# A change to a kernel

A Trainium2 kernel in raw Bass. Each change is traced through the code before it is run; then its result is given, and at the end why.

## The inputs

The reference program's inputs, by name, type and shape:

~~~text
x: float32 [50000, 128]
src: int32 [12500]
dst: int32 [12500]
edge_attr_128: float32 [12500, 128]
edge_attr_20: float32 [12500, 20]
edge_weight: float32 [12500]
L0_gnn_bn_weight: float32 [128]
L0_gnn_bn_bias: float32 [128]
L0_gnn_bn_mean: float32 [128]
L0_gnn_bn_var: float32 [128]
L0_gnn_t: float32 []
L0_gnn_W1: float32 [128, 256]
L0_gnn_b1: float32 [256]
L0_gnn_ln_weight: float32 [256]
L0_gnn_ln_bias: float32 [256]
L0_gnn_W2: float32 [256, 128]
L0_gnn_b2: float32 [128]
L1_gnn_w1: float32 [128, 128]
L1_gnn_b1: float32 [128]
L1_gnn_w2: float32 [128, 128]
L1_gnn_b2: float32 [128]
L1_gnn_gamma: float32 [128]
L1_gnn_beta: float32 [128]
L2_gnn_W_in2f: float32 [128, 128]
L2_gnn_W_f1: float32 [20, 128]
L2_gnn_b_f1: float32 [128]
L2_gnn_W_f2: float32 [128, 128]
L2_gnn_b_f2: float32 [128]
L2_gnn_W_o1: float32 [128, 128]
L2_gnn_b_o1: float32 [128]
L2_gnn_W_o2: float32 [128, 128]
L2_gnn_b_o2: float32 [128]
L3_gnn_W1l: float32 [128, 128]
L3_gnn_b1l: float32 [128]
L3_gnn_W1r: float32 [128, 128]
L3_gnn_W2l: float32 [128, 128]
L3_gnn_b2l: float32 [128]
L3_gnn_W2r: float32 [128, 128]
~~~

## The kernel

This version passes the check below. Parts that the changes do not touch are left out, as marked.

~~~python
import concourse.bass as bass
import numpy as np
from concourse import mybir
from contextlib import ExitStack
F32, BF16, I32 = mybir.dt.float32, mybir.dt.bfloat16, mybir.dt.int32
# ... lines 6 to 11 stand in the diff
U = 4
EPS = 1e-5
NOWHERE = 100000
# ... lines 15 to 26 left out
    def __init__(self, k, c):
        self.k, self.c = k, c
        self.slot = c % U
# ... lines 30 to 37 left out
def wait(eng, sem, at, per=1, late=0, base=0):
# ... lines 39 to 43 left out
def wait_slot(eng, sems, at, per=16, late=0):
# ... lines 45 to 58 left out
def rows(table, at, base=0):
    ap = table[bass.ds(at.n * G + base, G), :] if not at.fixed() else table[at.n * G + base:at.n * G + base + G, :]
    return ap.rearrange("(p r) d -> p (r d)", p=P)
def move(eng, out, in_, sem):
    eng.dma_start(out[0:SPLIT], in_[0:SPLIT]).then_inc(sem, 16)
    eng.dma_start(out[SPLIT:P], in_[SPLIT:P]).then_inc(sem, 16)
class Kit:
    def __init__(self, nc):
        self.nc, self.taken = nc, []
    def sem(self, name):
        self.taken.append(self.nc.alloc_semaphore(name=name))
        return self.taken[-1]
# ... lines 71 to 76 left out
def sem_list(K, name, n=U):
    return [K.sem(f"{name}{i}") for i in range(n)]
def setup(nc, K, I):
    def keep(name, shape, dt=F32):
        return K.ctx.enter_context(nc.sbuf_tensor(name, shape, dt))
    def sem(name):
        return K.sem(name)
    K.ident = keep("ident", [128, 128])
    K.eps, K.one, K.tiny = keep("eps", [128, 1]), keep("one", [128, 1]), keep("tiny", [128, 1])
    K.bn_sum, K.fold, K.bs, K.bo = keep("bn_sum", [128, 2]), keep("fold", [128, 8]), keep("bs", [128, 1]), keep("bo", [128, 1])
    K.last = keep("last", [P, EG, R])
    K.spc, K.alone = keep("spc", [128, 128]), keep("alone", [128, 128])
    K.ones3 = keep("ones3", [128, 128], BF16)
    K.ones_all = K.ones3
    K.col = {n: i for i, n in enumerate(COLS)}
    K.cols = keep("cols", [128, len(COLS)])
    K.mats = keep("mats", [128, 1920])
    K.W1c, K.W2 = K.mats[:, 0:256], K.mats[:, 256:512].rearrange("p (h n) -> p h n", h=2)
    K.wi = {n: i for i, n in enumerate(WEIGHTS)}
    K.bo2_rows = K.mats[:, 1792:1920]
    K.wf1 = keep("wf1", [RBF, 128])
    K.bias, K.bias_y = keep("bias", [128, 384], BF16), keep("bias_y", [128, 512], BF16)
    K.bias_s, K.bias_u = keep("bias_s", [128, 512], BF16), keep("bias_u", [128, 512], BF16)
    K.twice, K.cm = keep("twice", [128, 128]), keep("cm", [128, 128])
# ... lines 101 to 109 stand in the diff
        def tmp(name, shape, dt=F32):
            return ctx.enter_context(nc.sbuf_tensor(name, shape, dt))
# ... lines 112 to 118 left out
        consts, made, sq, split, wide, slots = sem("consts"), sem("made"), sem("sq"), sem("split"), sem("wide"), sem("slots")
        with nc.Block() as block:
# ... lines 121 to 127 left out
            def _(act):
# ... lines 129 to 138 left out
                for h in range(2):
                    nc.scalar.activation(K.bias_y[:, 256 * h:256 * h + 256], K.bias[:, 0:256], ACT.Copy).then_inc(wide, 1)
# ... lines 141 to 147 left out
            def _(pool):
                nc.gpsimd.memset(K.ident[:, :], 0.0).then_inc(consts, 1)
                nc.gpsimd.memset(K.eps[:, :], EPS).then_inc(consts, 1)
# ... lines 151 to 159 stand in the diff
                def link(ins):
                    chain[0] += 1
                    ins.then_inc(made, 1)
                    dve.wait_ge(made, chain[0])
# ... lines 164 to 196 left out
                link(nc.vector.tensor_tensor(K.c("o0"), K.c("bn_bias"), K.c("o0"), ALU.subtract))
                dve.wait_ge(centred, 1)
# ... lines 199 to 204 stand in the diff
                link(nc.vector.tensor_scalar(fl2[:, :, :], fl[:, :, :], float(NOWHERE), None, ALU.mult))
                link(nc.vector.tensor_tensor(K.to_d[:, :, :], K.dst, fl2[:, :, :], ALU.add))
def scatter_rows(nc, pool, table, idx, data, sem, limit):
# ... lines 208 to 212 left out
def gather_rows(nc, pool, data, table, idx, sem, before=lambda g: None):
    for g in range(EG):
        before(g)
        for r in range(R):
            pool.indirect_dma_start(out=data(g, r), out_offset=None, in_=table,
                                    in_offset=bass.IndirectOffsetOnAxis(ap=idx[:, g, r:r + 1], axis=0)).then_inc(sem(g), 16)
def steps(n, stages):
    lag = max(s[0] for s in stages)
    for i in range(n + lag):
        for late, stage in stages:
            if 0 <= i - late < n:
                stage(i - late)
def past(eng, sem, t, per=1):
# ... lines 226 to 232 left out
def walk(seq, stages, ahead=13):
# ... lines 234 to 242 left out
class Deferred:
    def __init__(self, nc, K, ctx):
        self.nc, self.K, self.count = nc, K, 0
        self.made, self.rows_in = K.sem("df_made"), K.sem("df_rows")
        self.rows, self.rest = [ctx.enter_context(nc.sbuf_tensor(f"df_{n}", [128, 2 * D], F32)) for n in ("rows", "rest")]
        self.part = [ctx.enter_context(nc.sbuf_tensor(f"df_part{i}", [128, 2 * D], BF16)) for i in range(3)]
        self.mean = ctx.enter_context(nc.sbuf_tensor("df_mean", [128, 2], F32))
    def load(self, sp):
        sp.dma_start(self.rows[:, :], self.K.I["brows"][:, 384:640]).then_inc(self.rows_in, 16)
    def link(self, dve, ins):
        self.count += 1
        ins.then_inc(self.made, 1)
        dve.wait_ge(self.made, self.count)
# ... lines 256 to 261 left out
        nc, K, rows, rest, part = self.nc, self.K, self.rows, self.rest, self.part
# ... lines 263 to 286 left out
def gen_all(nc, K, out):
    ctx = ExitStack()
    def sb(n, shape, dt=F32, k=2):
        return [ctx.enter_context(nc.sbuf_tensor(f"g_{n}{i}", shape, dt)) for i in range(k)]
    def sem(n):
        return K.sem(f"g_{n}")
# ... lines 293 to 297 left out
    NX = 8
# ... lines 299 to 304 left out
    with ctx:
        X = sb("x", [128, G], k=NX)
        HT, SQ, Z, ZT = sb("hT", [128, G]), sb("sq", [P, R, 256]), sb("z", [P, R, 256]), sb("zT", [128, 2, G])
        SQO = sb("sqo", [P, R, D])
        SS, LS, RS, SO, LO, RD = [sb(n, [P, R]) for n in ("ss", "ls", "rs", "so", "lo", "rd")]
        X1 = sb("x1", [P, R, D], k=U)
        zero, unset = sb("zero", [P, R * D], k=1)[0], sb("unset", [P, R * D], k=1)[0]
# ... lines 312 to 318 stand in the diff
        pY, pZ, pO, pE = K.ps[0:3], K.pairs[3], K.ps[3:5], K.ps[5]
        x_in, stored = sem_list(K, "g_xin", NX), K.x1_stored
        xs_in, xd_in, at_in, dT_in = sem_list(K, "g_xs", 3), sem_list(K, "g_xd", 3), sem_list(K, "g_at", 3), sem_list(K, "g_dT", 2)
        hid, y, sq, red, ls, rs, z, zT, zr, o, sqo, so, lo, rd, x1, zeroed = [sem(n) for n in (
            "hid", "y", "sq", "red", "ls", "rs", "z", "zT", "zr", "o", "sqo", "so", "lo", "rd", "x1", "zeroed")]
        cleared, marked = K.cleared, K.marked
        xsT, hn, xdT, xdc, m2, ms, lg, mx0, mx, c1, d1, d2, ex, me, den, num, lden, inv, ag, ha, same, pens = [sem(n) for n in (
# ... lines 326 to 329 left out
        noded, map_init, map_set, map_got = [sem(n) for n in ("noded", "map_init", "map_set", "map_got")]
        with nc.Block() as block:
            @block.gpsimd
            def _(pool):
                nc.gpsimd.iota(node[:, :], pattern=[[1, N // P]], base=0, channel_multiplier=N // P).then_inc(noded, 1)
                for g in range(EG):
# ... lines 336 to 359 stand in the diff
                def load(q, t):
                    past(sp, o, q - NX)
                    sp.dma_start(X[q % NX][:, :], K.I["xT"][128 * t:128 * t + 128, :]).then_inc(x_in[q % NX], 16)
                def attr(q, g):
                    past(sp, m2, g - 3)
                    sp.dma_start(AT[g % 3][:, :], K.I["aT"][128 * g:128 * g + 128, :]).then_inc(at_in[g % 3], 16)
                def store(q):
                    kind, t = seq[q]
                    base = G * t + (N if kind == "edge" else 0)
# ... lines 369 to 382 left out
                def next_stage(q):
                    if q == len(seq) - 12:
# ... lines 385 to 388 left out
                        sp.dma_start(K.row_map[:, :], K.M.rearrange("(t n) o -> t (n o)", t=NG)).then_inc(K.map_in, 16)
# ... lines 390 to 393 left out
                sp.dma_start(K.M.rearrange("(p n) o -> p (n o)", p=P), node[:, :]).then_inc(map_init, 16)
                sp.wait_ge(zeroed, 2)
# ... lines 396 to 401 stand in the diff
                    kind, t = seq[q]
# ... lines 403 to 429 left out
                def turn_xs(q, g):
# ... lines 431 to 443 stand in the diff
                def bank_free(use):
# ... lines 445 to 614 left out
    def __init__(self, nc, K, bank, ctx):
        self.nc, self.K, self.bank = nc, K, bank
        self.made, self.told = K.sem("pr_made"), K.sem("pr_told")
        self.count = 0
    def link(self, dve, ins):
        self.count += 1
        ins.then_inc(self.made, 1)
        dve.wait_ge(self.made, self.count)
    def on_tensor(self, pe, n):
        nc, K, bank = self.nc, self.K, self.bank
# ... lines 625 to 631 left out
        nc, K, bank = self.nc, self.K, self.bank
# ... lines 633 to 641 left out
def gin(nc, K):
# ... lines 643 to 651 left out
    ctx = ExitStack()
    with ctx:
        def sb(n, shape, dt=F32, k=2):
            return [ctx.enter_context(nc.sbuf_tensor(f"gin_{n}{i}", shape, dt)) for i in range(k)]
        def sem(n):
            return K.sem(f"gin_{n}")
        XT, UT, SUM = sb("xT", [128, G]), sb("uT", [128, G]), sb("sum", [128, G])
        SU = sb("su", [128, NQ], k=1)[0]
# ... lines 660 to 666 stand in the diff
        ends, tops = sb("ends", [1, EG + 1], k=1)[0], sb("tops", [1, EG + 1], k=1)[0]
        pX, pU, pR, pS = K.ps[0:2], K.ps[2:4], K.ps[4:7], K.ps[7]
        ein, got, kept, stored, stored_e = [sem_list(K, f"gin_{n}", k) for n, k in (
# ... lines 670 to 672 left out
        def x1_landed(eng):
            for i in range(U):
                eng.wait_ge(K.x1_stored[i], 32 * ((NG + EG - i + U - 1) // U))
        xT, xs, sT, scan, u, ut, sq, acc, zeroed, hp, hr, masked, small_in, placed, made, turned, inv, totals = [sem(n) for n in (
# ... lines 677 to 684 left out
        with nc.Block() as block:
            @block.gpsimd
            def _(pool):
# ... lines 688 to 701 stand in the diff
                    kind, t = seq[q]
# ... lines 703 to 708 left out
                    else:
                        if t >= 2:
                            past(sp, xT, dst_at[t - 2])
                        move(sp, flat(XE[t % 2]), slots_of(K.x1, t, N), ein[t % 2])
                def keep(q):
# ... lines 714 to 720 stand in the diff
                    if kind == "dst":
                        move(sp, slots_of(K.h, t, N), flat(HE[t % 2]), stored_e[t % 2])
# ... lines 723 to 726 left out
                sp.dma_start(now[:, :], K.I["dpad"][1:E + 1, :].rearrange("(g e) o -> g (e o)", g=EG)).then_inc(small_in, 16)
                sp.dma_start(before[:, :], K.I["dpad"][0:E, :].rearrange("(g e) o -> g (e o)", g=EG)).then_inc(small_in, 16)
                for i in range(-6, NQ + 4):
# ... lines 730 to 735 left out
                    if i == 20:
# ... lines 737 to 743 stand in the diff
                for i in range(3):
                    sp.wait_ge(stored[i], 32 * ((NG // 2 - i + 2) // 3))
# ... lines 746 to 748 left out
            def _(pe):
                def turn_s(q):
                    kind, g = seq[q]
                    if kind == "dst":
                        past_slot(pe, got, g, 16 * R)
# ... lines 754 to 760 stand in the diff
                    if kind == "node":
# ... lines 762 to 768 left out
                def first(q):
# ... lines 770 to 816 left out
                def square(q):
                    past(act, hp, q)
                    past(act, acc, q - 2)
                    nc.scalar.activation(QR[q % 2][:, :], pR[q % 3][0:P, :], ACT.Square).then_inc(sq, 1)
# ... lines 821 to 856 left out
                def link(ins):
                    chain[0] += 1
                    ins.then_inc(made, 1)
                    dve.wait_ge(made, chain[0])
# ... lines 861 to 910 left out
    def __init__(self, nc, K, pm, pa):
        self.nc, self.K, self.pm, self.pa = nc, K, pm, pa
        self.made, self.sq, self.e, self.ln, self.pc, self.hm = [K.sem(f"bn_{n}") for n in ("made", "sq", "e", "ln", "pc", "hm")]
        self.c = [K.fold[:, i:i + 1] for i in range(8)]
    def on_vector(self, dve):
        nc, K, c, n = self.nc, self.K, self.c, 1.0 / N
        chain = [0]
        def link(ins):
            chain[0] += 1
            ins.then_inc(self.made, 1)
            dve.wait_ge(self.made, chain[0])
# ... lines 922 to 939 left out
        nc, K, c = self.nc, self.K, self.c
# ... lines 941 to 950 left out
        nc, K = self.nc, self.K
# ... lines 952 to 955 left out
    def __init__(self, nc, K, name, ctx, width=D):
        self.nc, self.K, self.width = nc, K, width
        self.sq_rows = ctx.enter_context(nc.sbuf_tensor(f"{name}_sq", [P, R, width], F32))
        self.s, self.l, self.r = [[ctx.enter_context(nc.sbuf_tensor(f"{name}_{n}{i}", [P, R], F32)) for i in range(2)] for n in "slr"]
        self.squared, self.summed, self.logged, self.root = [K.sem(f"{name}_{n}") for n in ("squared", "summed", "logged", "root")]
    def square(self, act, k, rows_, ready):
        past(act, ready, k)
        past(act, self.summed, k - 1)
        self.nc.scalar.activation(self.sq_rows[:, :, :].rearrange("p r d -> p (r d)"), rows_, ACT.Square).then_inc(self.squared, 1)
# ... lines 965 to 970 left out
    def log_of(self, act):
        return lambda k: self.log(act, k)
# ... lines 973 to 981 left out
    def times(self, k):
        return spread_cols(self.r[k % 2][:, :], self.width)
def flat(tile):
    return tile[:, :, :].rearrange("p r d -> p (r d)")
def slots_of(table, k, base=0):
    return table[base + G * k:base + G * k + G, :].rearrange("(p r) d -> p (r d)", p=P)
def banked(bank):
    return bank[0:P, :].rearrange("p (r d) -> p r d", r=R)
class Pairs:
    def __init__(self, nc, K, name, ctx):
        self.nc, self.K = nc, K
        self.sq_rows = ctx.enter_context(nc.sbuf_tensor(f"{name}_sq", [P, 2 * R, D], F32))
        self.s, self.l, self.r = [[ctx.enter_context(nc.sbuf_tensor(f"{name}_{n}{i}", [P, 2 * R], F32)) for i in range(2)] for n in "slr"]
        self.squared, self.summed, self.logged, self.root = [K.sem(f"{name}_{n}") for n in ("squared", "summed", "logged", "root")]
    def square(self, act, k, rows_, ready, per):
        past(act, ready, k, per)
        past(act, self.summed, k - 1)
        self.nc.scalar.activation(flat(self.sq_rows), rows_, ACT.Square).then_inc(self.squared, 1)
# ... lines 1000 to 1012 left out
    def times(self, k):
        return self.r[k % 2][:, :].rearrange("p (r o) -> p r o", o=1).to_broadcast([P, 2 * R, D])
# ... lines 1015 to 1018 left out
class Nodes:
    def __init__(self, nc, K, out, name, ctx, first, count, banks, outs=3, given=None):
        def sb(n, shape, dt=F32, k=2):
            return [ctx.enter_context(nc.sbuf_tensor(f"{name}_{n}{i}", shape, dt)) for i in range(k)]
        def sem(n):
            return K.sem(f"{name}_{n}")
        self.nc, self.K, self.table, self.begin, self.count = nc, K, out, first, count
        self.pH, self.pA, self.pX, self.pU, self.pC = banks
# ... lines 1027 to 1037 left out
        (self.hT, self.bt, self.back, self.a, self.x2, self.b, self.x3, self.x3T, self.xt, self.u, self.ht, self.cs, self.done) = [
            sem(n) for n in ("hT", "bt", "back", "a", "x2", "b", "x3", "x3T", "xt", "u", "ht", "cs", "done")]
# ... lines 1040 to 1181 left out
    def __init__(self, nc, K, out, name, ctx, first, count, banks, given):
        super().__init__(nc, K, out, name, ctx, first, count, banks, 2, given)
        self.WAS = [ctx.enter_context(nc.sbuf_tensor(f"{name}_was{i}", [P, 2 * R, D], F32)) for i in range(2)]
        self.SET = [ctx.enter_context(nc.sbuf_tensor(f"{name}_set{i}", [P, 2 * R], I32)) for i in range(2)]
        self.win, self.isset, self.freed = sem_list(K, f"{name}_win", 2), K.sem(f"{name}_isset"), K.sem(f"{name}_freed")
# ... lines 1187 to 1218 left out
def nodes_alone(nc, K, out, count, side, ahead):
    ctx = ExitStack()
    with ctx:
        n = Nodes(nc, K, out, "al", ctx, 0, count, (K.ps[0], K.ps[1:3], K.ps[3:5], K.ps[5], K.pairs[3]))
        with nc.Block() as block:
# ... lines 1224 to 1240 left out
            @block.vector
            def _(dve):
# ... lines 1243 to 1249 stand in the diff
        def sb(n, shape, dt=F32, k=2):
            return [ctx.enter_context(nc.sbuf_tensor(f"{name}_{n}{i}", shape, dt)) for i in range(k)]
        def sem(n):
            return K.sem(f"{name}_{n}")
        X, H = sb("x", [P, R, D], k=3), sb("h", [P, R, D], k=3)
# ... lines 1255 to 1263 left out
        pT, pB, pX, pH, pG, pW, pM, pC = K.ps
        bn = Fold(nc, K, pC, pM)
        xin, fin, sin, kept = [sem_list(K, f"{name}_{n}", k) for n, k in (("xin", 3), ("fin", 3), ("sin", 4), ("kept", 3))]
# ... lines 1267 to 1270 left out
        with nc.Block() as block:
            @block.gpsimd
            def _(pool):
                nc.gpsimd.memset(order[:, :, :], 1.0).then_inc(tr, 1)
                pool.wait_ge(tr, 1)
                nc.gpsimd.affine_select(out=order[:, :, :], in_=order[:, :, :], compare_op=ALU.is_ge, fill=0.0, base=0,
                                        pattern=[[P, R], [-1, G]], channel_multiplier=1).then_inc(tr, 1)
                nc.gpsimd.iota(trash[:, :], pattern=[[P, R]], base=N + E, channel_multiplier=1,
                               allow_small_or_imprecise_dtypes=True).then_inc(tr, 1)
                for k in range(rounds):
# ... lines 1281 to 1289 stand in the diff
                def load(k):
                    g = last - k
# ... lines 1292 to 1301 left out
                def keep(k):
                    past(sp, x2, k)
                    move(sp, slots_of(K.x2d, last - k), flat(X2[k % 3]), kept[k % 3])
# ... lines 1305 to 1312 left out
            def _(pe):
# ... lines 1314 to 1352 left out
                def combine(k):
# ... lines 1354 to 1359 stand in the diff
                                                 start=r == j, stop=r == R - 1)
# ... lines 1361 to 1364 left out
            def _(act):
                def relu_b(k):
# ... lines 1367 to 1370 left out
                    nc.scalar.activation(BT[k % 2][:, :], pT[:, 0:G], ACT.Relu, bias=K.bo[:, :], scale=K.bs[:, :]).then_inc(bt, 1)
# ... lines 1372 to 1389 left out
                def rows_m(k):
                    past(act, mT, k)
                    past(act, cp, k - 2)
# ... lines 1393 to 1399 stand in the diff
                           (1, copy_x2), (0, expo), (2, rows_m), (0, lambda k: na.square(act, k, flat(A[k % 2]), a)), (0, log)])
            @block.vector
            def _(dve):
# ... lines 1403 to 1464 left out
                nc.vector.tensor_scalar(FR[:, :, :], K.from_[:, :, :], 1.0, None, ALU.mult).then_inc(sc, 1)
# ... lines 1466 to 1470 left out
                nc.vector.tensor_tensor(diff[:, :, :], K.from_[:, :, :], K.slot[:, :, :], ALU.subtract).then_inc(rows_a, 1)
                nc.vector.tensor_scalar(inside[:, :, :], K.from_[:, :, :], N - 0.5, None, ALU.is_gt).then_inc(rows_a, 1)
# ... lines 1473 to 1475 left out
                dve.wait_ge(rows_a, 3)
# ... lines 1477 to 1500 stand in the diff
    def ahead(sp):
        sp.wait_ge(added, 16 * R * (EG - rounds))
        for k in range(3):
            if k < 2:
                ins.load(sp, k)
# ... lines 1506 to 1516 stand in the diff
        return self.CR[:, k, :].rearrange("p (r d) -> p r d", r=R)
    def load(self, sp, k):
        move(sp, flat(self.X[k % 2]), slots_of(self.K.xs1, k), self.xin[k % 2])
    def load_d(self, sp, k):
        move(sp, flat(self.XD[k % 3]), slots_of(self.K.x2d, k), self.din[k % 3])
        move(sp, flat(self.YD[k % 3]), slots_of(self.K.acc, k, N), self.din[k % 3])
# ... lines 1523 to 1540 stand in the diff
        move(sp, halves(self.H[n]), pair_of(self.K.h, NG // 2 - LATE + n), self.xin[n])
        move(sp, halves(self.X[n]), pair_of(self.K.x1, NG // 2 - LATE + n), self.xin[n])
# ... lines 1543 to 1550 stand in the diff
            eng.wait_ge(self.kept_s[i], 32 * ((EG - i + 1) // 2))
            eng.wait_ge(self.kept_d[i], 32 * ((EG - i + 1) // 2))
    def all_kept(self, eng):
        self.rows_kept(eng)
        for i in range(2):
            eng.wait_ge(self.kept_t[i], 16 * ((EG - i + 1) // 2))
        for i in range(3):
            eng.wait_ge(self.kept_x[i], 32 * ((EG - i + 2) // 3))
    def all_sent(self, eng, tiles):
        for i in range(4):
            eng.wait_ge(self.sent[i], 16 * R * ((tiles - i + 3) // 4))
def edges_middle(nc, K, out, ins, ends):
    name = "em"
    ctx = ExitStack()
    with ctx:
        def sb(n, shape, dt=F32, k=2):
            return [ctx.enter_context(nc.sbuf_tensor(f"{name}_{n}{i}", shape, dt)) for i in range(k)]
        def sem(n):
            return K.sem(f"{name}_{n}")
        X, Y, XD, YD = ins.X, ins.Y, ins.XD, ins.YD
        xin, din, got, IV = ins.xin, ins.din, ins.got, ins.IV
        K.taken += xin + din + got
        BT, YT, YTD = sb("bT", [128, G]), sb("yT", [128, G]), sb("ydT", [128, G])
        A, B, BD, C = sb("a", [P, R, D]), sb("b", [P, R, D], k=3), sb("bd", [P, R, D], k=3), ins.slot
# ... lines 1575 to 1579 left out
        pT, pB, pG, pO, pX, pU, pH, pC = K.ps
# ... lines 1581 to 1855 left out
def edges_last(nc, K, out, ends):
    name = "el"
    ctx = ExitStack()
    with ctx:
        def sb(n, shape, dt=F32, k=2):
            return [ctx.enter_context(nc.sbuf_tensor(f"{name}_{n}{i}", shape, dt)) for i in range(k)]
        def sem(n):
            return K.sem(f"{name}_{n}")
# ... lines 1864 to 1876 stand in the diff
                def get(k):
# ... lines 1878 to 1888 stand in the diff
                for k in range(EG):
# ... lines 1890 to 1919 left out
            def _(pe):
                def turn(k):
                    past_slot(pe, got, k, 16 * R)
# ... lines 1923 to 1929 stand in the diff
                    past(pe, c, k - 2)
# ... lines 1931 to 1938 left out
                    m.then_inc(cs, 1)
# ... lines 1940 to 1942 left out
            def _(act):
                def copy(k):
                    past(act, hT, k)
                    past(act, scan, k - 2)
                    nc.scalar.activation(HT[k % 2][:, :], pT[k % 2][:, 0:G], ACT.Copy).then_inc(ht, 1)
# ... lines 1948 to 1954 stand in the diff
                def sums(k):
                    past(dve, ht, k)
                    past(dve, scan, k - 1)
                    past(dve, me, k - 2)
                    nc.vector.tensor_tensor_scan(SUM[k % 2][:, :], K.same[:, G * k:G * k + G], HT[k % 2][:, :],
                                                 0.0 if k == 0 else SUM[1 - k % 2][:, G - 1:G], ALU.mult, ALU.add).then_inc(scan, 1)
                def average(k):
# ... lines 1962 to 1964 left out
                    nc.vector.tensor_tensor(ME[k % 2][:, :], SUM[k % 2][:, :], IV[k % 2][:, :], ALU.mult).then_inc(me, 1)
# ... lines 1966 to 1976 stand in the diff
                steps(EG, [(1, residual), (1, norm.reduce_of(dve)), (0, sums), (1, apply), (0, average)])
def program(nc, I, out):
    K = Kit(nc)
    K.I = I
    K.ctx = ExitStack()
    with K.ctx:
# ... lines 1983 to 1989 stand in the diff
        K.h3 = nc.dram_tensor("h3", [2 * E, D], F32).ap()
        K.h3dT = nc.dram_tensor("h3_of_dst_T", [EG * 128, G], F32).ap()
        K.inv = nc.dram_tensor("inverse_count", [EG, G], F32).ap()
        setup(nc, K, I)
        K.end_phase()
        def sem(n):
            return K.sem(n)
        K.x1_stored, K.gin_xin = K.lasting("g_stored", U), K.lasting("gin_xin", 4)
        K.cleared, K.marked, K.map_in = [K.lasting(n, 1)[0] for n in ("g_cleared", "g_marked", "gin_map_in")]
        with ExitStack() as both:
# ... lines 2000 to 2002 left out
            K.end_phase()
# ... lines 2004 to 2017 stand in the diff
        edges_middle(nc, K, out, ins, ends)
# ... lines 2019 to 2023 left out
def laid_out(inputs):
# ... lines 2025 to 2027 left out
    mats = [a["L0_gnn_W1"], a["L0_gnn_W2"][0:128], a["L0_gnn_W2"][128:256], a["L1_gnn_w1"], a["L1_gnn_w2"], a["L2_gnn_W_in2f"],
            a["L2_gnn_W_f2"], a["L2_gnn_W_o1"], a["L2_gnn_W_o2"], a["L3_gnn_W1l"].T, a["L3_gnn_W1r"].T, a["L3_gnn_W2l"].T,
            a["L3_gnn_W2r"].T, np.broadcast_to(a["L2_gnn_b_o2"], (128, 128))]
    brows = [a["L0_gnn_b1"], a["L0_gnn_b2"], a["L3_gnn_b2l"], a["L2_gnn_b_o2"]]
# ... lines 2032 to 2038 stand in the diff
        "aT": a["edge_attr_128"].reshape(EG, G, D).transpose(0, 2, 1).reshape(EG * D, G),
# ... lines 2040 to 2063 left out
~~~

## The check

Each version is built for the chip and then run in the instruction-level simulator with its race detector on. The run must end, and the outputs must be finite and agree with the reference within bounds. A version can fail by a data race, a semaphore race, a deadlock, NaN or inf, wrong values, a read of memory that it has not written, or a refusal by the build. The simulator fills memory that was never written with NaN and refuses most reads of bytes that still belong to an earlier tile.

## Change 1, to the kernel above

~~~diff
--- before.py
+++ after.py
@@ -6,6 +6,7 @@
 ALU, ACT, AX = mybir.AluOpType, mybir.ActivationFunctionType, mybir.AxisListType
 N, E, D, RBF = 50000, 12500, 128, 20
 P, R = 125, 4
+PAD = 128 - P
 G = P * R
 NG, EG = N // G, E // G
 SPLIT = 112
@@ -101,9 +102,12 @@
     K.same = keep("same", [128, E + 1], BF16)
     K.half, K.ob = keep("half", [128, 1]), keep("ob", [128, 1])
     K.b2c, K.b1s, K.b1d = [keep(n, [128, 1]) for n in ("b2c", "b1s", "b1d")]
-    idx = keep("idx", [P, 3, EG, R], I32)
-    K.src, K.dst, nxt = idx[:, 0], idx[:, 1], idx[:, 2]
-    K.from_, K.first, K.of_h3, K.to_d, K.slot = [keep(n, [P, EG, R], I32) for n in ("from_", "first_", "of_h3", "to_d", "d_slot")]
+    idx = keep("idx", [128, 3, EG, R], I32)
+    K.src_all, K.dst_all, nxt = idx[:, 0], idx[:, 1], idx[0:P, 2]
+    K.from_all, K.first_all, K.of_h3_all, K.to_d_all, K.slot_all = [keep(n, [128, EG, R], I32) for n in (
+        "from_", "first_", "of_h3", "to_d", "d_slot")]
+    K.src, K.dst, K.from_, K.first, K.of_h3, K.to_d, K.slot = [t[0:P] for t in (
+        K.src_all, K.dst_all, K.from_all, K.first_all, K.of_h3_all, K.to_d_all, K.slot_all)]
     K.c = lambda n: K.cols[:, K.col[n]:K.col[n] + 1]
     K.W = lambda n: K.mats[:, 512 + 128 * K.wi[n]:640 + 128 * K.wi[n]]
     with ExitStack() as ctx:
@@ -151,9 +155,10 @@
                 pool.wait_ge(consts, 2)
                 nc.gpsimd.affine_select(out=K.ident[:, :], in_=K.ident[:, :], compare_op=ALU.not_equal, fill=1.0, base=0,
                                         pattern=[[-1, 128]], channel_multiplier=1).then_inc(consts, 1)
-                nc.gpsimd.iota(K.slot[:, :, :], pattern=[[G, EG], [1, R]], base=N, channel_multiplier=R).then_inc(slots, 1)
+                nc.gpsimd.iota(K.slot_all[:, :, :], pattern=[[G, EG], [1, R]], base=N, channel_multiplier=R).then_inc(slots, 1)
+                nc.gpsimd.iota(K.first_all[:, :, :], pattern=[[0, EG], [PAD, R]], base=N + E + G - P, channel_multiplier=1).then_inc(slots, 1)
                 nc.gpsimd.memset(K.tiny[:, :], 1e-16).then_inc(slots, 1)
-                pool.wait_ge(slots, 2)
+                pool.wait_ge(slots, 3)
             @block.vector
             def _(dve):
                 chain = [0]
@@ -199,6 +204,8 @@
                 link(nc.vector.tensor_scalar(K.half[:, :], K.ps[0][:, 0:1], 0.25, None, ALU.mult))
                 link(nc.vector.tensor_tensor(K.ob[:, :], K.c("s0"), K.half[:, :], ALU.mult))
                 link(nc.vector.tensor_tensor(K.ob[:, :], K.c("o0"), K.ob[:, :], ALU.subtract))
+                link(nc.vector.memset(K.of_h3_all[:, :, :], 0))
+                link(nc.vector.memset(K.to_d_all[:, :, :], NOWHERE))
                 dve.wait_ge(idx_in, 16)
                 link(nc.vector.tensor_tensor(fl[:, :, :], K.dst, nxt, ALU.is_equal))
                 link(nc.vector.tensor_scalar(K.last[:, :, :], fl[:, :, :], -1.0, 1.0, ALU.mult, ALU.add))
@@ -312,7 +319,7 @@
         node = sb("node", [P, N // P], I32, k=1)[0]
         pen = sb("pen", [128, E], BF16, k=1)[0]
         dT = sb("dT", [128, CH + 1], I32)
-        XS, XD, AT = sb("xs", [P, R, D], k=3), sb("xd", [P, R, D], k=3), sb("at", [128, G], k=3)
+        XS, XD, AT = sb("xs", [128, R, D], k=3), sb("xd", [128, R, D], k=3), sb("at", [128, G], k=3)
         HN, MS, LG, MX, DD, EX, ME, DEN, NUM, AG = (sb("hn", [128, G]), sb("ms", [128, G]), sb("lg", [128, G]), sb("mx", [128, G + 1]),
                                                     sb("dd", [128, 2, G]), sb("ex", [128, 2, G]), sb("me", [128, G]), sb("den", [128, G]),
                                                     sb("num", [128, G]), sb("ag", [128, G]))
@@ -336,24 +343,24 @@
                     past(pool, xsT, g - 3)
                     for r in range(R):
                         pool.indirect_dma_start(out=XS[g % 3][:, r, :], out_offset=None, in_=K.I["x"],
-                                                in_offset=bass.IndirectOffsetOnAxis(ap=K.src[:, g, r:r + 1], axis=0)).then_inc(xs_in[g % 3], 16)
+                                                in_offset=bass.IndirectOffsetOnAxis(ap=K.src_all[:, g, r:r + 1], axis=0)).then_inc(xs_in[g % 3], 16)
                     past(pool, xdT, g - 3)
                     for r in range(R):
                         pool.indirect_dma_start(out=XD[g % 3][:, r, :], out_offset=None, in_=K.I["x"],
-                                                in_offset=bass.IndirectOffsetOnAxis(ap=K.dst[:, g, r:r + 1], axis=0)).then_inc(xd_in[g % 3], 16)
+                                                in_offset=bass.IndirectOffsetOnAxis(ap=K.dst_all[:, g, r:r + 1], axis=0)).then_inc(xd_in[g % 3], 16)
                     if g == 0:
                         pool.wait_ge(map_init, 16)
                     if g == 13:
                         pool.wait_ge(map_set, 16 * EG * R)
                     for h in range(2 * g, min(2 * g + 2, EG)):
                         for r in range(R):
-                            pool.indirect_dma_start(out=K.M, out_offset=bass.IndirectOffsetOnAxis(ap=K.to_d[:, h, r:r + 1], axis=0),
-                                                    in_=K.slot[:, h, r:r + 1], in_offset=None, bounds_check=N - 1,
+                            pool.indirect_dma_start(out=K.M, out_offset=bass.IndirectOffsetOnAxis(ap=K.to_d_all[:, h, r:r + 1], axis=0),
+                                                    in_=K.slot_all[:, h, r:r + 1], in_offset=None, bounds_check=N - 1,
                                                     oob_is_err=False).then_inc(map_set, 16)
                     for h in range(max(0, 2 * g - 26), EG if g == EG - 1 else max(0, 2 * g - 24)):
                         for r in range(R):
-                            pool.indirect_dma_start(out=K.from_[:, h, r:r + 1], out_offset=None, in_=K.M,
-                                                    in_offset=bass.IndirectOffsetOnAxis(ap=K.src[:, h, r:r + 1], axis=0)).then_inc(map_got, 16)
+                            pool.indirect_dma_start(out=K.from_all[:, h, r:r + 1], out_offset=None, in_=K.M,
+                                                    in_offset=bass.IndirectOffsetOnAxis(ap=K.src_all[:, h, r:r + 1], axis=0)).then_inc(map_got, 16)
                 pool.wait_ge(map_got, 16 * EG * R)
             @block.sync
             def _(sp):
@@ -396,6 +403,7 @@
                 walk(seq, [(-5, "node", lambda q, t: t > 1 and load(q, t)), (-12, "edge", attr), (-12, "edge", ids_of),
                            (6, "all", store), (6, "all", clear), (0, "all", next_stage)])
                 move(sp, slots_of(K.acc, EG, N), zero[:, :], cleared)
+                sp.dma_start(K.acc[N + E + G:N + E + G + R * PAD, :], zero[0:R * PAD, 0:D]).then_inc(cleared, 16)
             @block.tensor
             def _(pe):
                 def first(q, b):
@@ -431,13 +439,13 @@
                     past_slot(pe, xs_in, g, 64)
                     bank_free(("xs", g))
                     for j in range(R):
-                        m = nc.tensor.transpose(pE[:, P * j:P * j + P], XS[g % 3][:, j, :], K.ident[0:P, 0:P])
+                        m = nc.tensor.transpose(pE[:, P * j:P * j + P], XS[g % 3][0:P, j, :], K.ident[0:P, 0:P])
                     m.then_inc(xsT, 1)
                 def turn_xd(q, g):
                     past_slot(pe, xd_in, g, 64)
                     bank_free(("xd", g))
                     for j in range(R):
-                        m = nc.tensor.transpose(pE[:, P * j:P * j + P], XD[g % 3][:, j, :], K.ident[0:P, 0:P])
+                        m = nc.tensor.transpose(pE[:, P * j:P * j + P], XD[g % 3][0:P, j, :], K.ident[0:P, 0:P])
                     m.then_inc(xdT, 1)
                 uses = []
                 walk(seq, [(-1, "edge", lambda q, g: uses.append(("xd", g))), (-8, "edge", lambda q, g: uses.append(("xs", g)))])
@@ -660,7 +668,7 @@
         map_, mask, neg = K.row_map, sb("mask", [128, G], BF16, k=1)[0], sb("neg", [128, 128], BF16, k=1)[0]
         QR, ACC, HE = sb("qr", [P, R * D]), sb("acc", [P, R * D]), sb("he", [P, R, D])
         X, HR = [K.first_pair] + sb("x", [P, 2 * R, D], k=3), sb("hr", [P, 2 * R, D], k=3)
-        XE, XS = sb("xe", [P, R, D]), sb("xs", [P, R, D], k=4)
+        XE, XS = sb("xe", [P, R, D]), sb("xs", [128, R, D], k=4)
         QD = sb("qd", [P, D], k=1)[0]
         now, before = sb("now", [EG, G], I32, k=1)[0], sb("before", [EG, G], I32, k=1)[0]
         place, start, run, zeros = [sb(n, [EG, G], k=1)[0] for n in ("place", "start", "run", "zeros")]
@@ -688,14 +696,14 @@
                 nc.gpsimd.iota(place[:, :], pattern=[[1, G]], base=1, channel_multiplier=G,
                                allow_small_or_imprecise_dtypes=True).then_inc(placed, 1)
                 x1_landed(pool)
-                pool.wait_ge(K.cleared, 32 * (NG + EG) + 32)
+                pool.wait_ge(K.cleared, 32 * (NG + EG) + 48)
                 pool.wait_ge(K.marked, 32 * 2 * LATE)
                 for g in range(EG):
                     past(pool, sT, g - 4)
                     past_slot(pool, kept, g - 4, 32)
                     for r in range(R):
                         pool.indirect_dma_start(out=XS[g % 4][:, r, :], out_offset=None, in_=K.x1,
-                                                in_offset=bass.IndirectOffsetOnAxis(ap=K.from_[:, g, r:r + 1], axis=0)).then_inc(got[g % 4], 16)
+                                                in_offset=bass.IndirectOffsetOnAxis(ap=K.from_all[:, g, r:r + 1], axis=0)).then_inc(got[g % 4], 16)
             @block.sync
             def _(sp):
                 def load(q):
@@ -714,7 +722,7 @@
                     kind, g = seq[q]
                     if kind == "dst":
                         past_slot(sp, got, g, 16 * R)
-                        move(sp, slots_of(K.xs1, g), flat(XS[g % 4]), kept[g % 4])
+                        move(sp, slots_of(K.xs1, g), flat(XS[g % 4])[0:P, :], kept[g % 4])
                 def store(q):
                     kind, t = seq[q]
                     past(sp, hr, q)
@@ -737,7 +745,7 @@
                         past(sp, inv, 0)
                         sp.dma_start(K.inv, run[:, :]).then_inc(small_in, 16)
                 sp.wait_ge(small_in, 48)
-                sp.wait_ge(K.cleared, 32 * (NG + EG) + 32)
+                sp.wait_ge(K.cleared, 32 * (NG + EG) + 48)
                 sp.wait_ge(K.marked, 32 * 2 * LATE)
                 for i in range(4):
                     sp.wait_ge(kept[i], 32 * ((EG - i + 3) // 4))
@@ -754,7 +762,7 @@
                         past(pe, scan, g - 1)
                         past(pe, made, 7)
                         for j in range(R):
-                            m = nc.tensor.transpose(pS[:, P * j:P * j + P], XS[g % 4][:, j, :], K.ident[0:P, 0:P])
+                            m = nc.tensor.transpose(pS[:, P * j:P * j + P], XS[g % 4][0:P, j, :], K.ident[0:P, 0:P])
                         m.then_inc(sT, 1)
                 def turn_x(q):
                     kind, t = seq[q]
@@ -1243,7 +1251,7 @@
                 steps(count, [(1, on(n.apply_a, dve)), (1, on(n.add_alone, dve)), (3, on(n.apply_c, dve)), (0, on(n.residual, dve, 0)),
                               (1, on(n.reduce_b, dve)), (0, on(n.residual, dve, 1)), (1, on(n.apply_b, dve)), (0, on(n.reduce_a, dve)),
                               (2, on(n.reduce_c, dve))])
-def edges_first(nc, K, CR, rounds, got_h):
+def edges_first(nc, K, CR_all, rounds, got_h):
     name, last = "ef", EG - 1
     ctx = ExitStack()
     with ctx:
@@ -1281,9 +1289,9 @@
                     past(pool, cr, k)
                     past(pool, fi, k)
                     past(pool, added, k - 1, 16 * R)
-                    sum_round(pool, K, CR, last - k, added)
+                    sum_round(pool, K, CR_all, last - k, added)
                     if k >= 1:
-                        h_rows(pool, K, CR, last - k + 1, got_h)
+                        h_rows(pool, K, CR_all, last - k + 1, got_h)
                 past(pool, added, rounds - 1, 16 * R)
             @block.sync
             def _(sp):
@@ -1354,6 +1362,8 @@
                     past(pe, mr, k)
                     past(pe, sel, k)
                     past(pe, cr, k - 1)
+                    if k == 0:
+                        nc.tensor.matmul(pC[:, :], K.ones3[:, :], K.bias_y[:, :], start=True, stop=True)
                     for j in range(R):
                         for r in range(j, R):
                             m = nc.tensor.matmul(pC[0:P, D * j:D * j + D], SEL[k % 2][:, r, P * j:P * j + P], MR[k % 2][:, r, :],
@@ -1393,7 +1403,7 @@
                     nc.scalar.activation(flat(MR[k % 2]), pM[0:P, :], ACT.Copy).then_inc(mr, 1)
                 def keep_c(k):
                     past(act, cp, k)
-                    nc.scalar.activation(CR[:, last - k, :], pC[0:P, :], ACT.Copy).then_inc(cr, 1)
+                    nc.scalar.activation(CR_all[:, last - k, :], pC[:, :], ACT.Copy).then_inc(cr, 1)
                 nc.scalar.preload_act_table_set("natural_log_exp_and_others")
                 bn.on_scalar(act)
                 steps(EG, [(1, na.log_of(act)), (1, lambda k: na.exp(act, k, rm)), (0, relu_b), (3, keep_c), (0, size), (0, positive),
@@ -1477,24 +1487,24 @@
                 nc.vector.scalar_tensor_tensor(out=K.of_h3[:, :, :], in0=K.slot[:, :, :], scalar=float(N), in1=diff[:, :, :],
                                                op0=ALU.subtract, op1=ALU.add).then_inc(rows_b, 1)
                 dve.wait_ge(rows_b, 1)
-def sum_round(pool, K, CR, g, added):
+def sum_round(pool, K, CR_all, g, added):
     for r in range(R):
-        pool.indirect_dma_start(out=K.acc, out_offset=bass.IndirectOffsetOnAxis(ap=K.first[:, g, r:r + 1], axis=0),
-                                in_=CR[:, g, r * D:r * D + D], in_offset=None, compute_op=ALU.add).then_inc(added, 16)
-def h_rows(pool, K, CR, m, got_h):
+        pool.indirect_dma_start(out=K.acc, out_offset=bass.IndirectOffsetOnAxis(ap=K.first_all[:, g, r:r + 1], axis=0),
+                                in_=CR_all[:, g, r * D:r * D + D], in_offset=None, compute_op=ALU.add).then_inc(added, 16)
+def h_rows(pool, K, CR_all, m, got_h):
     for r in range(R):
-        pool.indirect_dma_start(out=CR[:, m, r * D:r * D + D], out_offset=None, in_=K.h,
-                                in_offset=bass.IndirectOffsetOnAxis(ap=K.from_[:, m, r:r + 1], axis=0)).then_inc(got_h, 16)
-def sums_and_gather(K, CR, rounds, added, got_h, ins):
+        pool.indirect_dma_start(out=CR_all[:, m, r * D:r * D + D], out_offset=None, in_=K.h,
+                                in_offset=bass.IndirectOffsetOnAxis(ap=K.from_all[:, m, r:r + 1], axis=0)).then_inc(got_h, 16)
+def sums_and_gather(K, CR_all, rounds, added, got_h, ins):
     def side(pool):
-        h_rows(pool, K, CR, EG - rounds, got_h)
+        h_rows(pool, K, CR_all, EG - rounds, got_h)
         for i, k in enumerate(range(rounds, EG)):
             past(pool, added, i - 1, 16 * R)
-            sum_round(pool, K, CR, EG - 1 - k, added)
+            sum_round(pool, K, CR_all, EG - 1 - k, added)
             if i >= 1:
-                h_rows(pool, K, CR, EG - k, got_h)
+                h_rows(pool, K, CR_all, EG - k, got_h)
         past(pool, added, EG - rounds - 1, 16 * R)
-        h_rows(pool, K, CR, 0, got_h)
+        h_rows(pool, K, CR_all, 0, got_h)
         for k in range(4):
             ins.get(pool, k)
         pool.wait_ge(got_h, 16 * R * EG)
@@ -1506,11 +1516,12 @@
             ins.load_d(sp, k)
     return side, ahead
 class Inputs:
-    def __init__(self, nc, K, CR, ctx):
-        def sb(n, k):
-            return [ctx.enter_context(nc.sbuf_tensor(f"em_{n}{i}", [P, R, D], F32)) for i in range(k)]
-        self.K, self.CR = K, CR
-        self.X, self.XD, self.YD, self.Y = sb("x", 2), sb("xd", 3), sb("yd", 3), sb("y", 4)
+    def __init__(self, nc, K, CR_all, ctx):
+        def sb(n, k, rows=P):
+            return [ctx.enter_context(nc.sbuf_tensor(f"em_{n}{i}", [rows, R, D], F32)) for i in range(k)]
+        self.K, self.CR = K, CR_all[0:P]
+        self.X, self.XD, self.YD, self.Y_all = sb("x", 2), sb("xd", 3), sb("yd", 3), sb("y", 4, 128)
+        self.Y = [y[0:P] for y in self.Y_all]
         self.IV = [ctx.enter_context(nc.sbuf_tensor(f"em_iv{i}", [128, G], F32)) for i in range(3)]
         self.xin, self.din, self.got = K.lasting("em_xin", 2), K.lasting("em_din", 3), K.lasting("em_got", 4)
     def slot(self, k):
@@ -1523,18 +1534,18 @@
         sp.dma_start(self.IV[k % 3][:, :], self.K.inv[k:k + 1, :].to_broadcast([128, G])).then_inc(self.din[k % 3], 16)
     def get(self, pool, k):
         for r in range(R):
-            pool.indirect_dma_start(out=self.Y[k % 4][:, r, :], out_offset=None, in_=self.K.acc,
-                                    in_offset=bass.IndirectOffsetOnAxis(ap=self.K.from_[:, k, r:r + 1], axis=0)).then_inc(self.got[k % 4], 16)
+            pool.indirect_dma_start(out=self.Y_all[k % 4][:, r, :], out_offset=None, in_=self.K.acc,
+                                    in_offset=bass.IndirectOffsetOnAxis(ap=self.K.from_all[:, k, r:r + 1], axis=0)).then_inc(self.got[k % 4], 16)
 class Ends:
-    def __init__(self, nc, K, CR, out):
-        self.nc, self.K, self.CR, self.out = nc, K, CR, out
+    def __init__(self, nc, K, CR_all, out):
+        self.nc, self.K, self.CR_all, self.CR, self.out = nc, K, CR_all, CR_all[0:P], out
         self.sent, self.kept_x = K.lasting("em_sent", 4), K.lasting("em_kept_x", 3)
         self.kept_s, self.kept_d, self.kept_t, self.xin = [K.lasting(f"em_{n}", k) for n, k in (
             ("kept_s", 2), ("kept_d", 2), ("kept_t", 2), ("late_xin", 3))]
         self.H, self.X, self.A, self.B, self.OUT = [[self.pair(a + 2 * i) for i in range(k)] for a, k in (
             (0, 3), (6, 3), (12, 2), (16, 2), (20, 2))]
         self.H[1], self.X[0] = self.X[0], self.H[1]
-        self.XD = CR[:, EG - 1, :].rearrange("p (r d) -> p r d", r=R)
+        self.XD = self.CR[:, EG - 1, :].rearrange("p (r d) -> p r d", r=R)
     def pair(self, s):
         return self.CR[:, s:s + 2, :].rearrange("p s (r d) -> p (s r) d", r=R)
     def load(self, sp, n):
@@ -1543,8 +1554,8 @@
     def put(self, pool, k):
         past_slot(pool, self.sent, k - 1, 16 * R)
         for r in range(R):
-            pool.indirect_dma_start(out=self.out, out_offset=bass.IndirectOffsetOnAxis(ap=self.K.first[:, k, r:r + 1], axis=0),
-                                    in_=self.CR[:, k, r * D:r * D + D], in_offset=None, bounds_check=N - 1,
+            pool.indirect_dma_start(out=self.out, out_offset=bass.IndirectOffsetOnAxis(ap=self.K.first_all[:, k, r:r + 1], axis=0),
+                                    in_=self.CR_all[:, k, r * D:r * D + D], in_offset=None, bounds_check=N - 1,
                                     oob_is_err=False).then_inc(self.sent[k % 4], 16)
     def rows_kept(self, eng):
         for i in range(2):
@@ -1864,13 +1875,13 @@
         n = LateNodes(nc, K, out, "lt", ctx, NG // 2 - LATE, LATE, (K.ps[0], K.ps[1:3], K.ps[3:5], K.ps[5], K.pairs[3]), ends)
         K.taken += ends.sent + ends.kept_x + ends.kept_s + ends.kept_d + ends.kept_t + ends.xin
         NH = EG - 1
-        H, XD = sb("h", [P, R, D], k=NH), sb("xd", [P, R, D]) + [ends.XD]
+        H, XD = sb("h", [128, R, D], k=NH), sb("xd", [P, R, D]) + [ends.XD]
         HT, SUM, ME, IV, HTD = sb("hT", [128, G]), sb("sum", [128, G]), sb("me", [128, G]), sb("iv", [128, G]), sb("hdT", [128, G], k=3)
-        C = sb("c", [P, R, D], k=3)
+        C = sb("c", [128, R, D], k=3)
         norm = Scaled(nc, K, f"{name}_n", ctx)
         pT, pC = K.ps[1:3], K.ps[3:5]
         got, din, sent = sem_list(K, "el_got", NH), sem_list(K, "el_din", 3), sem_list(K, "el_sent", 3)
-        hT, ht, scan, me, cs, c, done = [sem(n) for n in ("hT", "ht", "scan", "me", "cs", "c", "done")]
+        hT, ht, scan, me, cs, c, done, blank = [sem(n) for n in ("hT", "ht", "scan", "me", "cs", "c", "done", "blank")]
         with nc.Block() as block:
             @block.gpsimd
             def _(pool):
@@ -1878,11 +1889,11 @@
                     past(pool, hT, k - NH)
                     for r in range(R):
                         pool.indirect_dma_start(out=H[k % NH][:, r, :], out_offset=None, in_=K.h3,
-                                                in_offset=bass.IndirectOffsetOnAxis(ap=K.of_h3[:, k, r:r + 1], axis=0)).then_inc(got[k % NH], 16)
+                                                in_offset=bass.IndirectOffsetOnAxis(ap=K.of_h3_all[:, k, r:r + 1], axis=0)).then_inc(got[k % NH], 16)
                 def put(k):
                     past(pool, done, k)
                     for r in range(R):
-                        pool.indirect_dma_start(out=out, out_offset=bass.IndirectOffsetOnAxis(ap=K.to_d[:, k, r:r + 1], axis=0),
+                        pool.indirect_dma_start(out=out, out_offset=bass.IndirectOffsetOnAxis(ap=K.to_d_all[:, k, r:r + 1], axis=0),
                                                 in_=C[k % 3][:, r, :], in_offset=None, bounds_check=N - 1,
                                                 oob_is_err=False).then_inc(sent[k % 3], 16)
                 ends.all_kept(pool)
@@ -1923,7 +1934,7 @@
                     past(pe, ht, k - 2)
                     past(pe, n.a, 2 * LATE - 1)
                     for j in range(R):
-                        m = nc.tensor.transpose(pT[k % 2][:, P * j:P * j + P], H[k % NH][:, j, :], K.ident[0:P, 0:P])
+                        m = nc.tensor.transpose(pT[k % 2][:, P * j:P * j + P], H[k % NH][0:P, j, :], K.ident[0:P, 0:P])
                     m.then_inc(hT, 1)
                 def second(k):
                     past_slot(pe, din, k, 64)
@@ -1948,7 +1959,7 @@
                 nc.scalar.preload_act_table_set("natural_log_exp_and_others")
                 ends.all_kept(act)
                 nodes_on_act(n, act)
-                steps(EG, [(1, lambda k: norm.square(act, k, flat(C[k % 3]), c)), (0, copy), (1, norm.log_of(act)),
+                steps(EG, [(1, lambda k: norm.square(act, k, flat(C[k % 3])[0:P, :], c)), (0, copy), (1, norm.log_of(act)),
                            (1, lambda k: norm.exp(act, k, done))])
             @block.vector
             def _(dve):
@@ -1966,11 +1977,15 @@
                 def residual(k):
                     past(dve, cs, k)
                     past_slot(dve, sent, k - 3, 16 * R)
-                    nc.vector.tensor_tensor(C[k % 3][:, :, :], XD[k % 3][:, :, :], banked(pC[k % 2]), ALU.add).then_inc(c, 1)
+                    if k == 0:
+                        dve.wait_ge(blank, 3)
+                    nc.vector.tensor_tensor(C[k % 3][0:P, :, :], XD[k % 3][:, :, :], banked(pC[k % 2]), ALU.add).then_inc(c, 1)
                 def apply(k):
                     past(dve, norm.root, k)
-                    nc.vector.tensor_tensor(C[k % 3][:, :, :], C[k % 3][:, :, :], norm.times(k), ALU.mult).then_inc(done, 1)
+                    nc.vector.tensor_tensor(C[k % 3][0:P, :, :], C[k % 3][0:P, :, :], norm.times(k), ALU.mult).then_inc(done, 1)
                 ends.all_sent(dve, EG - 1)
+                for i in range(3):
+                    nc.vector.memset(C[i][:, :, :], 0.0).then_inc(blank, 1)
                 steps(LATE, [(1, on(n.apply_a, dve)), (1, on(n.add_alone, dve)), (3, on(n.apply_c, dve)), (0, on(n.residual, dve, 0)),
                              (1, on(n.reduce_b, dve)), (0, on(n.residual, dve, 1)), (1, on(n.apply_b, dve)), (0, on(n.reduce_a, dve)),
                              (3, on(n.which, dve)), (3, on(n.blend, dve)), (2, on(n.reduce_c, dve))])
@@ -1983,7 +1998,7 @@
         K.pairs = [K.ctx.enter_context(nc.psum_tensor(f"banks{i}", [128, 1024], F32)) for i in range(4)]
         K.ps = [K.pairs[i // 2][:, 512 * (i % 2):512 * (i % 2) + 512] for i in range(8)]
         K.M = nc.dram_tensor("row_of", [N, 1], I32).ap()
-        K.acc = nc.dram_tensor("acc", [N + E + G, D], F32).ap()
+        K.acc = nc.dram_tensor("acc", [N + E + G + R * PAD, D], F32).ap()
         K.x1 = nc.dram_tensor("x1", [N + E, D], F32).ap()
         K.h = nc.dram_tensor("h", [N + E, D], F32).ap()
         K.xs1, K.x2d, K.x3d = [nc.dram_tensor(n, [E, D], F32).ap() for n in ("x1_of_src", "x2_of_dst", "x3_of_dst")]
@@ -2004,14 +2019,14 @@
             gin(nc, K)
             K.end_phase()
         big = ExitStack()
-        CR = big.enter_context(nc.sbuf_tensor("combined", [P, EG, R * D], F32))
+        CR_all = big.enter_context(nc.sbuf_tensor("combined", [128, EG, R * D], F32))
         ROUNDS, PAIRS = 10, NG // 2 - LATE
         got_h = K.lasting("h_got", 1)[0]
-        edges_first(nc, K, CR, ROUNDS, got_h)
+        edges_first(nc, K, CR_all, ROUNDS, got_h)
         K.end_phase()
         inputs = ExitStack()
-        ins, ends = Inputs(nc, K, CR, inputs), Ends(nc, K, CR, out)
-        side, ahead = sums_and_gather(K, CR, ROUNDS, sem("added"), got_h, ins)
+        ins, ends = Inputs(nc, K, CR_all, inputs), Ends(nc, K, CR_all, out)
+        side, ahead = sums_and_gather(K, CR_all, ROUNDS, sem("added"), got_h, ins)
         nodes_alone(nc, K, out, PAIRS, side, ahead)
         K.taken.append(got_h)
         K.end_phase()
@@ -2032,7 +2047,7 @@
     end = np.full(1, -1, np.int32)
     dst = a["dst"].astype(np.int32)
     def by_slot(v):
-        return v.reshape(EG, R, P).transpose(2, 0, 1).reshape(P, EG * R)
+        return np.pad(v.reshape(EG, R, P).transpose(2, 0, 1).reshape(P, EG * R), ((0, PAD), (0, 0)))
     out = {
         "x": a["x"],
         "xT": a["x"].reshape(NG, P, R, D).transpose(0, 3, 2, 1).reshape(NG * D, G),
~~~

### Trace

1. Inventory, in diff order.
- `PAD = 3`.
- `idx` and five index tiles grow to 128 partitions, with `[0:P]` views under the old names.
- Setup on the pool queue: `K.slot_all` iota, a new `K.first_all` iota, `slots` wait 2 to 3.
- Setup on Vector: memsets of `of_h3_all` and `to_d_all`.
- `gen_all`: `XS`, `XD` to 128 rows; gathers and the map scatter use the `_all` indices; one more `acc` clear; transposes read `[0:P]`.
- `gin`: `XS` to 128 rows; `cleared` waits 32 to 48; store and transpose take `[0:P]`.
- `edges_first`: `CR_all`; a full-bank matmul into `pC` at k == 0; `keep_c` copies 128 partitions.
- Helpers, `Inputs`, `Ends`: the `_all` forms, `Y_all`.
- `edges_last`: `H`, `C` at 128 rows; memset of `C` counted on `blank`.
- `acc` gains 12 rows; `CR_all` replaces `CR`; `by_slot` pads three zero rows.

2. Index contents in partitions 125 to 127. `np.pad` gives 0 for `src`, `dst` and the third block, so `K.I["x"]` row 0 is fetched, which is legal. The load of `idx` itself is left out; its padded source and 128-row tile agree. `nxt = idx[0:P, 2]` and `K.dst` keep P rows, matching `fl`.

3. `first_all`: value N+E+G-125+3r+p. At p=125, r=0 this is N+E+G; at p=127, r=3 it is N+E+G+11. With G=500 and N+E=62500 these are rows 63000 to 63011. `acc` has 62500+500+12 = 63012 rows, so the last index fits. Are the pad rows distinct inside one accumulate and across the four of one round? For r they are 3r+{0,1,2}, twelve different rows. The DMA page of the Trainium skill says repeated destination indices lose addends and that accumulates touching the same bytes need a semaphore between them. Here repetition occurs only between rounds, where `past(pool, added, k - 1, 16 * R)` stands.

4. Who initialises those twelve rows? `sp.dma_start(K.acc[N + E + G:...], zero[0:R * PAD, 0:D])` moves 12 by 128 to 12 by 128, after `sp.wait_ge(zeroed, 2)` on that queue. `cleared` counts 32 for each of 125 clears, 32 for the final move and 16 now: 4000+48. Both printed waits in `gin` ask for 4048, the full total, so neither can pass with a DMA outstanding.

5. The other index tiles. `to_d_all` is memset to 100000, above the bound N-1 = 49999 of both its scatters, so pad rows are dropped. `of_h3_all` is 0, inside `h3`. Each memset goes through `link`, so the later writes of the `[0:P]` views follow completion. `slot_all` pad values only feed the map scatter, whose pad destinations are dropped. `from_all` pads receive M[0], a valid row number below N+E, and `map_got` counts are unchanged at 16 per DMA. The iota into `first_all` ends before the pool leaves setup, by `pool.wait_ge(slots, 3)`; its three increments are iota, iota, memset. Whether another engine waits on `slots` is in left-out lines.

6. `gen_all` and `gin` gathers. For g=0..2, `past(pool, xsT, g - 3)` is open; at g=3 slot 0 is refilled after `xsT` reaches 1, which follows the transposes that waited for 64 on `xs_in[0]`. Wider destinations change no count. At g=24 the slot is 0, with the same guard. In `gin`, slots are mod 4 and both `sT` and `kept` guard reuse. The `[0:P]` transposes keep K=125 with `ident[0:P, 0:P]`. `flat(XS[g % 4])[0:P, :]` is 125 by 512, matching `slots_of`.

7. The `pC` bank. Are partitions 125 to 127 written before `keep_c` reads them? At k == 0, `nc.tensor.matmul(pC[:, :], K.ones3[:, :], K.bias_y[:, :], start=True, stop=True)` has bf16 operands, M=128 and 512 fp32 columns, exactly one bank. `bias_y` was filled over both 256-column halves in setup. The later groups start per j and finish before the next j, so a cleared bank bit harms no open sum. The PSUM page of the Trainium skill says the clear touches bits, not data, so the pad data stays readable in every round. Rows 0 to 124 are overwritten by each group's start.

8. Bank sharing: `Fold(nc, K, pC, pM)` used `pC` earlier. The new matmul follows `past(pe, mr, k)`, and `mr` descends from `relu_b`, which needs the folded `K.bs` and `K.bo`. The old first combine claimed the same bank at the same place. On later rounds `past(pe, cr, k - 1)` holds the PE until `keep_c` has read. `CR_all` pads are thus finite before `sum_round`, which waits `past(pool, cr, k)`.

9. `h_rows` refills all 128 rows of slot last-k+1 only after `added` for round k-1, so the accumulate has finished reading. At the end `pool.wait_ge(got_h, 16 * R * EG)` covers all slots. `Ends.put` reads `CR_all[:, k, ...]`: rows 0 to 124 are the results, and pads hold `h` rows from this gather. Its pad destinations, at least 63000, are dropped by `bounds_check=N - 1`. `Y_all` pads fetch `acc[M[0]]`, finite, and `Y` keeps P rows for its readers.

10. `C` in `edges_last`. `put` sends `C[k % 3][:, r, :]`, with pads from the memset. The order is memset, `blank` to 3, `dve.wait_ge(blank, 3)` at k == 0, residual, apply, `done`, pool. That covers all three slots, since trips 1 and 2 come later on the Vector queue. At k=3, `past_slot(dve, sent, k - 3, 16 * R)` protects slot 0, and the pads stay zero.

11. Does that early memset hit bytes that the previous phase still uses? Vector waits only `ends.all_sent(dve, EG - 1)` before it, whereas pool and act call `ends.all_kept`. The `kept_*` stores of `edges_middle` may still be reading its freed tiles, and the earlier first write to `C` came behind `cs`, hence behind the pool's wait. A conflict needs `C` to fall on one of those source tiles. The allocations at lines 1575 to 1579 and inside `Nodes`, which `LateNodes` calls through `super()`, are left out, as is the end of `edges_middle`, so overlap cannot be shown. `C` comes after 24 tiles of `H` (49152 bytes per partition), the `LateNodes` tiles and eleven G-wide tiles, so it lies far up. This stays possible, not established.

12. Space: widening partitions adds no bytes per partition, since the allocator reserves all 128 anyway. One semaphore is added, for `blank`.

13. Weighing. Every pad row traced has a writer before its first read, unique or dropped destinations, and matching counts. The riskiest new access that closes is the 128-row read of `pC`, closed by the k == 0 full-bank matmul. The remaining doubt is the memset of `C` against stores still in flight, which would be a data race if addresses coincide. Printed lines do not establish that overlap, so a pass is forecast with moderate confidence.

Verdict before the run: it passes the check (chance of passing: 63 in 100).

### Result

The version passed the check. It also gave the right result on a Trainium2 chip.

## Why change 1 passed

A near version read memory that it had not written, or went out of bounds:

~~~text
RuntimeError: Attempt to read data for psum tensor banks3 (id: 4) accessed memory that's partially uninitialized
~~~

From that version to this one:

~~~diff
--- before.py
+++ after.py
@@ -1363,4 +1363,6 @@
                     past(pe, sel, k)
                     past(pe, cr, k - 1)
+                    if k == 0:
+                        nc.tensor.matmul(pC[:, :], K.ones3[:, :], K.bias_y[:, :], start=True, stop=True)
                     for j in range(R):
                         for r in range(j, R):
~~~

`keep_c` now copies `pC[:, :]`, all 128 partitions and 512 columns, into `CR_all`. Each combine group writes only `pC[0:P, D * j:D * j + D]`, partitions 0 to 124. Rows 125 to 127 therefore need a writer of their own, and this is where the widening could most easily break.

The writer is `nc.tensor.matmul(pC[:, :], K.ones3[:, :], K.bias_y[:, :], start=True, stop=True)` at `k == 0`. It has M = 128 and 512 fp32 columns, one whole 2 KiB bank. One write is enough: later groups write partitions 0 to 124, and their `start` clears bits, not data (the PSUM page of the Trainium skill). `past(act, cp, k)` stands before the copy, and `past(pe, cr, k - 1)` holds the next combine until the copy is done; the increment of `cp` is in left-out lines.

The near version differs only by lacking those two lines, and was refused: "psum tensor banks3 ... partially uninitialized". `pC` is the eighth of `K.ps`, the upper half of `banks3`; the message names no instruction, but the copy in `keep_c` is the only PSUM read that this change widens. The deciding rule is the check's own refusal of unwritten memory, shown by the message. The former kernel copied `pC[0:P, :]`, so nothing unwritten was read.

The widened version also gave the right result on the chip. The near version on a chip is not run.

The trace in hindsight. The forecast was right. Step 7 decided it: it asked who writes partitions 125 to 127 before `keep_c`, and closed on the matmul that the near version lacks. Recounted: rows 63000 to 63011 of 63012; `cleared` 32 × 125 + 32 + 16 = 4048; 24 tiles of `H` make 49152 bytes.

Step 8 rests on left-out lines for the path from `relu_b` to `mr`. Steps 5 and 11 name their own left-out lines: other waiters on `slots`, and the allocations. Step 11's doubt about the early memset of `C` against stores still in flight was not reported by the race detector here; that does not prove an ordering on the chip, though the chip run was right.

To carry over. When a PSUM copy is widened from 125 to 128 partitions, check that some instruction writes the added partitions over every column read before the first copy, and that later groups leave their data alone.
